# A change to a kernel

A Trainium2 kernel in raw Bass. Each change is traced through the code before it is run; then its result is given, and at the end why.

## The inputs

From the reference program:

~~~python
kernel_name = 'mk_adj_resnorm_d4_adj_r2_ca4e2f'
~~~

The reference program's inputs, by name, type and shape:

~~~text
x: float32 [1354, 256]
adj: float32 [1354, 1354]
L0_gnn_weight: float32 [256, 256]
L1_gnn_W_sa: float32 [256, 256]
L1_gnn_a_sa: float32 [1, 512]
L1_gnn_W_gcnb: float32 [256, 256]
L1_gnn_b_gcnb: float32 [256]
L1_gnn_Wa: float32 [1, 512]
L1_gnn_ba: float32 [1]
L1_gnn_Wb: float32 [1, 512]
L1_gnn_bb: float32 [1]
L2_gnn_W: float32 [256, 256]
L2_gnn_b: float32 [256]
L3_gnn_W_stack: float32 [2, 256, 512]
~~~

## The kernel

This version passes the check below. Parts that the changes do not touch are left out, as marked.

~~~python
from contextlib import ExitStack
import concourse.bass as bass
from concourse import mybir
F32 = mybir.dt.float32
BF16 = mybir.dt.bfloat16
ALU = mybir.AluOpType
ACT = mybir.ActivationFunctionType
AX = mybir.AxisListType
P = 128
BANK = 512
LN_EPS = 1e-5
ATTN_EPS = 1e-5
SLOPE = 0.01
MASKED = -3.0e38
class Count:
    def __init__(self, sem, credit=0):
        self.sem, self.credit = sem, credit
    def done(self, n):
        return n + self.credit
    def room(self, i):
        return i + 1
class Chain:
    def __init__(self, eng, sem, steps, i):
        self.eng, self.sem, self.base, self.steps, self.n = eng, sem, i * steps, steps, 0
    def link(self, ins):
        self.n += 1
        assert self.n <= self.steps
        ins.then_inc(self.sem, 1)
        self.eng.wait_ge(self.sem, self.base + self.n)
def pipeline(eng, tiles, stages, apart=0):
    end = tiles - apart
    deep = max(lag for _, lag in stages)
    def step(s, parity, lo, hi):
        for stage, lag in stages:
            if lo - lag >= 0 and hi - lag < tiles:
                stage(s - lag, (parity - lag) % 2)
    first = deep + (end - deep) % 2
    for s in range(first):
        step(s, s % 2, s, s)
    with eng.Fori(0, (end - first) // 2) as turn:
        for d in range(2):
            step(turn * 2 + (first + d), (first + d) % 2, first, end - 1)
    for s in range(end, tiles + deep):
        step(s, s % 2, s, s)
def gnn_stack(nc, x, adj, w0, w_sa, a_sa, w_gcn, b_gcn, wa, ba, wb, bb, w2, b2, w3, out):
    N, D = x.shape
    T = -(-N // P)
    FULL = N // P
    TAIL = N - FULL * P
    NP = T * P
    KD = D // P
    assert D == 2 * P and T - FULL == 1 and w3.shape[0] == 2
    CH = [(c, min(c + BANK, N)) for c in range(0, N, BANK)]
    EB = BANK // P
    def kk(k):
        return P if k < FULL else TAIL
    ctx = ExitStack()
    with ctx:
        ctx.enter_context(nc.allow_non_contiguous_dma(reason="weight vectors as columns"))
        def sb(name, shape, dt=F32):
            return ctx.enter_context(nc.sbuf_tensor(name, shape, dt))
        def sem(name, credit=0):
            s = Count(ctx.enter_context(nc.semaphore(name)), credit)
            counts.append(s)
            return s
        counts = []
        adjT = sb("adjT", [P, T, NP])
        x_all = sb("x_all", [P, T, D])
        feats = sb("feats", [P, T, 2, D + 2])
        xs = sb("xs", [P, 2, D])
        xTs = sb("xTs", [P, 2, KD, P])
        vbuf = sb("vbuf", [P, 2, D])
        proj_s = sb("proj_s", [P, 2, 2 * D])
        WhTs = sb("WhTs", [P, 2, KD, P])
# ... lines 75 to 87 left out
        nsr = sb("nsr", [P, T, 1])
        nsl = sb("nsl", [P, NP])
# ... lines 90 to 94 left out
        mv = sb("mv", [P, 2, 2])
        veps = sb("veps", [P, 2, 1])
        rstd = sb("rstd", [P, 2, 1])
# ... lines 98 to 105 left out
        SLOT = T * D * 4
        arena = sb("arena", [P, 7 * T * D])
        base = nc.sbuf_base - 7 * SLOT
        def at(name, slot, shape, dt=F32, skip=0):
            return nc.alloc_sbuf_tensor_at(name, shape, dt, offset=base + slot * SLOT + skip)
        adj_rows = at("adj_rows", 0, [P, 2, NP])
        HALF = SLOT // 2
# ... lines 113 to 118 left out
        escore = at("escore", 1, [P, 2, T, P])
# ... lines 120 to 125 left out
        WT = [at("WT0", 0, [P, 2 * KD, NP]), at("WT1", 4, [P, 2 * KD, NP])]
        x1 = at("x1", 6, [P, T, D])
        w0n = at("w0n", 4, [P, KD, D])
        KB = 2 * KD * D
# ... lines 130 to 133 left out
        posT = at("posT", 5, [P, KD, NP], BF16, HALF)
        a_b = at("a_b", 6, [P, 2 * D], F32, 4 * KB)
        dots = at("dots", 6, [P, D], F32, 8 * KB)
        hidden = at("hidden", 2, [P, D])
        h_rest = at("h_rest", 2, [P, D], F32, 4 * D)
        psum = ctx.enter_context(nc.psum_tensor("psum", [P, 8, BANK], F32))
        Wh = [feats[:, :, 0, 0:D], feats[:, :, 1, 0:D]]
        def bank(b, lo_=0, hi_=BANK):
            return psum[:, b, lo_:hi_]
        def bankb(b):
            return psum[:, b, :].bitcast(BF16)
# ... lines 145 to 147 left out
        late_in = sem("late_in")
# ... lines 149 to 156 left out
            def __init__(s, n):
                s.agg_done = sem(n + "_agg_done", 2)
                s.acc_read = sem(n + "_acc_read", 2)
                s.fin_chain = sem(n + "_fin_chain")
                s.var_ready = sem(n + "_var_ready")
                s.rstd_ready = sem(n + "_rstd_ready")
                s.xs_ready = sem(n + "_xs_ready")
                s.x_stored = sem(n + "_x_stored", 2)
                s.xs_turned = sem(n + "_xs_turned", 2)
                s.xT_ready = sem(n + "_xT_ready", 1)
                s.proj_done = sem(n + "_proj_done", 2)
                s.proj_ready = sem(n + "_proj_ready", 1)
        A, B, C, D1, D2 = (Phase(n) for n in ("binary", "attn", "mean", "gat1", "gat2"))
        BANKS_T = -(-T // EB)
# ... lines 171 to 175 left out
        aggz_done, score_chain, pool_chain = sem("aggz_done", 2), sem("score_chain"), sem("pool_chain")
# ... lines 177 to 179 left out
        hid_chain = sem("hid_chain")
        mask_ready = sem("mean_mask_ready")
        class Gat:
            def __init__(s, n):
                s.WhTs_ready = sem(n + "_WhTs_ready")
                s.scores_done = sem(n + "_scores_done", 2)
                s.max_ready = sem(n + "_max_ready", 1)
                s.probs_ready = sem(n + "_probs_ready", 1)
                s.turned = sem(n + "_turned", 2)
                s.probsT_ready = sem(n + "_probsT_ready", 1)
        G = [Gat("g1"), Gat("g2")]
        class Turn:
            def __init__(s, n):
                s.proj_s_ready = sem(n + "_proj_s_ready", 1)
                s.turned = sem(n + "_WT_turned", 2)
                s.WT_ready = sem(n + "_WT_ready", 1)
        TC, TD = Turn("mean"), Turn("gat1")
        block = ctx.enter_context(nc.Block())
        def credits(eng, *cs):
            for c in cs:
                eng.sem_inc(c.sem, c.credit)
        @block.sync
        def _(sp):
            sp.dma_start(x_all[:, 0:FULL, :], x[0:FULL * P, :].rearrange("(t p) d -> p t d", p=P)).then_inc(x_in.sem, 16)
            sp.wait_ge(pads_zero.sem, 1)
            sp.dma_start(x_all[0:64, FULL, :], x[FULL * P:FULL * P + 64, :]).then_inc(x_in.sem, 16)
            sp.dma_start(x_all[64:TAIL, FULL, :], x[FULL * P + 64:N, :]).then_inc(x_in.sem, 16)
            def load_rows(i, p):
                sp.wait_ge(adjT_turned.sem, (i + 1) * BANKS_T)
                sp.dma_start(adj_rows[:, p, 0:N], adj[i * P:(i + 1) * P, :] if isinstance(i, int) else
                             adj[bass.ds(i * P, P), :]).then_inc(adj_in[p].sem, 16)
            with sp.Fori(0, FULL // 2) as pair:
                load_rows(pair * 2, 0)
                load_rows(pair * 2 + 1, 1)
            sp.wait_ge(adjT_turned.sem, (FULL + 1) * BANKS_T)
            sp.dma_start(adj_rows[0:64, 0, 0:N], adj[FULL * P:FULL * P + 64, :]).then_inc(adj_in_tail.sem, 16)
            sp.dma_start(adj_rows[64:TAIL, 0, 0:N], adj[FULL * P + 64:N, :]).then_inc(adj_in_tail.sem, 16)
            def store(i, p):
                sp.wait_ge(D2.xs_ready.sem, D2.xs_ready.done(i + 1))
                sp.dma_start(out[bass.ds(i * P, P), :], xs[:, p, :]).then_inc(out_done[p].sem, 16)
            with sp.Fori(0, FULL // 2) as pair:
                store(pair * 2, 0)
                store(pair * 2 + 1, 1)
            sp.wait_ge(D2.xs_ready.sem, D2.xs_ready.done(T))
            sp.dma_start(out[FULL * P:N, :], xs[0:TAIL, 0, :]).then_inc(out_done[0].sem, 16)
            sp.wait_ge(out_done[0].sem, 16 * (T + 1) // 2 + out_done[0].credit)
            sp.wait_ge(out_done[1].sem, 16 * (T // 2) + out_done[1].credit)
        @block.gpsimd
        def _(pool):
# ... lines 229 to 245 left out
            pool.dma_start(b1b[:, :], b_gcn.partition_broadcast(P)).then_inc(late_in.sem, 16)
            pool.dma_start(b2b[:, :], b2.partition_broadcast(P)).then_inc(late_in.sem, 16)
            pool.dma_start(W2[:, :, :], w2.rearrange("(k p) n -> p k n", p=P)).then_inc(late_in.sem, 16)
            for l in range(2):
                pool.dma_start(W3[:, l, :, :], w3[l].rearrange("(k p) n -> p k n", p=P)).then_inc(late_in.sem, 16)
            pool.wait_ge(consts_ready.sem, 1)
            def rsqrt(ph):
                def stage(i, p):
                    pool.wait_ge(ph.var_ready.sem, ph.var_ready.done(i + 1))
                    nc.gpsimd.tensor_tensor(rstd[:, p, :], veps[:, p, :], nhalf[:, :], ALU.pow).then_inc(ph.rstd_ready.sem, 1)
                return stage
            def store_x(ph, dst):
                def stage(i, p):
                    pool.wait_ge(ph.xs_ready.sem, ph.xs_ready.done(i + 1))
                    nc.gpsimd.tensor_copy(dst[:, bass.ds(i, 1), :], xs[:, p:p + 1, :]).then_inc(ph.x_stored.sem, 1)
                return stage
            pipeline(pool, T, [(rsqrt(A), 1), (store_x(A, x_all), 1)])
            pipeline(pool, T, [(rsqrt(B), 1), (store_x(B, x_all), 1)])
            pipeline(pool, T, [(rsqrt(C), 1), (store_x(C, x_all), 1)])
            def stage_WhT(g, t, wt):
                def stage(i, p):
                    pool.wait_ge(t.WT_ready.sem, t.WT_ready.done(i + 1))
                    pool.wait_ge(g.scores_done.sem, g.scores_done.room(i))
                    nc.gpsimd.tensor_copy(WhTs[:, p, :, :], wt[:, 0:KD, bass.ds(i * P, P)]).then_inc(g.WhTs_ready.sem, 1)
                return stage
            pipeline(pool, T, [(stage_WhT(G[0], TC, WT[0]), 0), (store_x(D1, x1), 2)])
            pipeline(pool, T, [(stage_WhT(G[1], TD, WT[1]), 0), (rsqrt(D2), 2)])
        @block.scalar
        def _(act):
            credits(act, A.xT_ready, B.xT_ready, C.xT_ready, D1.xT_ready, adjT_banks_read,
                    TC.proj_s_ready, TD.proj_s_ready, TC.WT_ready, TD.WT_ready, G[0].probs_ready, G[1].probs_ready)
            act.dma_start(w0n[:, :, :], w0.rearrange("(k p) d -> p k d", p=P)).then_inc(w0_in.sem, 16)
            act.dma_start(W1[:, :, 0:D], w_gcn.rearrange("(k p) n -> p k n", p=P)).then_inc(w_in.sem, 16)
            act.dma_start(W1[:, :, D:2 * D], w_sa.rearrange("(k p) n -> p k n", p=P)).then_inc(w_in.sem, 16)
            act.wait_ge(w0T_ps.sem, 1)
            nc.scalar.activation(w0T[:, :, :], bankb(7)[:, 0:KD * D].rearrange("p (k n) -> p k n", k=KD),
# ... lines 282 to 288 left out
            def xT_evac(ph, b):
                def stage(i, p):
                    act.wait_ge(ph.xs_turned.sem, ph.xs_turned.done(i + 1))
                    act.wait_ge(ph.proj_done.sem, ph.proj_done.room(i))
                    nc.scalar.activation(xTs[:, p, :, :], bank(b, 0, D).rearrange("p (k n) -> p k n", k=KD),
                                         ACT.Copy).then_inc(ph.xT_ready.sem, 1)
                return stage
# ... lines 296 to 304 left out
            def middle_bits(i, p):
                act.wait_ge(rest_ready.sem, i + 1)
                act.wait_ge(A.agg_done.sem, A.agg_done.room(i))
                nc.scalar.activation(mid[:, p, :, :], rest[:, :, :], ACT.Copy).then_inc(mid_ready.sem, 1)
            pipeline(act, T, [(xT_evac(A, 5), 3), (adj_evac, 0), (middle_bits, 0)])
            def copy_adj(i, p):
                if isinstance(i, int) and i == 0:
                    act.wait_ge(adjT_turned.sem, adjT_turned.done(BANKS_T * T))
                act.wait_ge(aggz_done.sem, aggz_done.room(i))
                nc.scalar.activation(adjTs[:, p, :, :], adjT[:, :, bass.ds(i * P, P)], ACT.Copy).then_inc(bprep_adj.sem, 1)
            def exp_scores(i, p):
                act.wait_ge(bprep_score.sem, i + 1)
                act.wait_ge(B.agg_done.sem, B.agg_done.room(i))
                nc.scalar.activation(eT[:, p, :, :], escore[:, p, :, :], ACT.Exp).then_inc(bprep_exp.sem, 1)
            def gates(i, p):
                act.wait_ge(att_in_ready.sem, i + 1)
                nc.scalar.activation(att_t[:, p, :], att_in[:, p, :], ACT.Tanh).then_inc(att_ready.sem, 1)
                act.wait_ge(gate_in_ready.sem, i + 1)
                nc.scalar.activation(vbuf[:, p, :], vbuf[:, p, :], ACT.Tanh, scale=0.5).then_inc(gate_ready.sem, 1)
            pipeline(act, T, [(xT_evac(B, 5), 3), (copy_adj, 0), (exp_scores, 0), (gates, 1)])
            def proj_evac(ph, t, wh):
                def stage(i, p):
                    act.wait_ge(ph.proj_done.sem, ph.proj_done.done(i + 1))
                    act.wait_ge(t.turned.sem, t.turned.room(i))
                    nc.scalar.activation(wh[:, bass.ds(i, 1), :], bank(7, 0, D).unsqueeze(1), ACT.Copy)
                    nc.scalar.activation(proj_s[:, p, :], bank(7), ACT.Copy).then_inc(t.proj_s_ready.sem, 1)
                return stage
            def WT_evac(t, wt, b):
                def stage(i, p):
                    act.wait_ge(t.turned.sem, t.turned.done(i + 1))
                    nc.scalar.activation(wt[:, :, bass.ds(i * P, P)], bank(b).rearrange("p (m n) -> p m n", n=P),
                                         ACT.Copy).then_inc(t.WT_ready.sem, 1)
                return stage
            pipeline(act, T, [(WT_evac(TC, WT[0], 6), 4), (xT_evac(C, 5), 3), (proj_evac(C, TC, Wh[0]), 3)])
            def exp_row(g):
                def stage(i, p):
                    act.wait_ge(g.max_ready.sem, g.max_ready.done(i + 1))
                    act.wait_ge(g.turned.sem, g.turned.room(i))
                    nc.scalar.activation(probs[:, p, 0:N], psum[:, 0:len(CH), :].rearrange("p b n -> p (b n)")[:, 0:N],
                                         ACT.Exp, bias=negmax[:, p, :], accum_out=esum[:, p, :]).then_inc(g.probs_ready.sem, 1)
                return stage
            pipeline(act, T, [(xT_evac(D1, 7), 3), (exp_row(G[0]), 0), (proj_evac(D1, TD, Wh[1]), 3), (WT_evac(TD, WT[1], 7), 3)])
            pipeline(act, T, [(exp_row(G[1]), 0)])
        @block.vector
        def _(dve):
# ... lines 350 to 378 left out
            for half, dst in ((0, nwl), (1, None)):
                for k in range(KD):
                    acc = nwl[:, k:k + 1] if half == 0 else Wcol[:, k, 4:5]
                    nc.vector.tensor_tensor_reduce(out=dots[:, :], in0=W1[:, k, D:2 * D],
                                                   in1=a_b[:, half * D:(half + 1) * D], scale=-1.0, scalar=0.0,
                                                   op0=ALU.mult, op1=ALU.add, accum_out=acc).then_inc(dve_setup.sem, 1)
                    dve.wait_ge(dve_setup.sem, 7 + half * KD + k)
            for k in range(KD):
                nc.vector.tensor_scalar(WLb[:, k, :], WLb[:, k, :], nwl[:, k:k + 1], None, ALU.add)
            nc.vector.tensor_scalar(hbab[:, :], babb[:, :], 0.5, None, ALU.mult).then_inc(cols_ready.sem, 1)
            dve.wait_ge(cols_ready.sem, 1)
            def norm(ph, i, p, c, free):
                c.link(nc.vector.bn_stats(stats[:, p, :], vbuf[:, p, :]))
                nc.vector.memset(idle[:, :], 0.0)
                c.link(nc.vector.bn_aggr(mv[:, p, :], stats[:, p, :]))
                nc.vector.tensor_scalar(veps[:, p, :], mv[:, p, 1:2], LN_EPS, None, ALU.add).then_inc(ph.var_ready.sem, 1)
                free(i, p)
                dve.wait_ge(ph.rstd_ready.sem, i + 1)
                nc.vector.tensor_scalar(xs[:, p, :], vbuf[:, p, :], mv[:, p, 0:1], rstd[:, p, :], ALU.subtract,
                                        ALU.mult).then_inc(ph.xs_ready.sem, 1)
            def xs_free(ph):
                def free(i, p):
                    dve.wait_ge(ph.xs_turned.sem, ph.xs_turned.room(i))
                    dve.wait_ge(ph.x_stored.sem, ph.x_stored.room(i))
                return free
            def rest_bits(i, p):
                if isinstance(i, int) and i == 0:
                    pass
# ... lines 407 to 413 left out
                last.then_inc(rest_ready.sem, 1)
            def lower_bits(i, p):
                dve.wait_ge(mid_ready.sem, i + 1)
                nc.vector.tensor_tensor(lo[:, p, :, :], rest[:, :, :], mid[:, p, :, :], ALU.subtract).then_inc(lo_ready.sem, 1)
            def finish_a(i, p):
                c = Chain(dve, A.fin_chain.sem, 3, i)
                dve.wait_ge(A.agg_done.sem, A.agg_done.done(i + 1))
                ins = nc.vector.scalar_tensor_tensor(out=vbuf[:, p:p + 1, :], in0=bank(3 + p, 0, D).unsqueeze(1), scalar=0.0,
                                                     in1=x_all[:, bass.ds(i, 1), :], op0=ALU.max, op1=ALU.add)
                c.link(ins)
                norm(A, i, p, c, xs_free(A))
            def evac_a(i, p):
                dve.wait_ge(A.proj_done.sem, A.proj_done.done(i + 1))
                nc.vector.tensor_copy(feats[:, bass.ds(i, 1), :, 0:D],
                                      bank(7).rearrange("p (a b n) -> p a b n", a=1, b=2))
                nc.vector.tensor_copy(feats[:, bass.ds(i, 1), 0:1, D:D + 2], bank(6, 0, 2).unsqueeze(1).unsqueeze(1))
                nc.vector.scalar_tensor_tensor(out=hattn[:, bass.ds(i, 1), :], in0=bank(6, 2, 4).unsqueeze(1), scalar=0.5,
                                               in1=hbab[:, :].unsqueeze(1), op0=ALU.mult, op1=ALU.add)
                nc.vector.tensor_copy(nsr[:, bass.ds(i, 1), :], bank(6, 4, 5).unsqueeze(1))
                nc.vector.tensor_copy(nsl[:, bass.ds(i * P, P)], bank(6, P, 2 * P)).then_inc(A.proj_ready.sem, 1)
            pipeline(dve, T, [(rest_bits, 0), (evac_a, 3), (lower_bits, 0), (finish_a, 1)])
            def scores_b(i, p):
                c = Chain(dve, score_chain.sem, 2, i)
                dve.wait_ge(B.agg_done.sem, B.agg_done.room(i))
                c.link(nc.vector.tensor_scalar(escore[:, p, :, :], adjT[:, :, bass.ds(i * P, P)], 0.0, MASKED, ALU.is_equal,
                                               ALU.mult))
                if isinstance(i, int) and i == 0:
                    dve.wait_ge(A.proj_ready.sem, A.proj_ready.done(T))
                for k in range(T):
                    ins = nc.vector.scalar_tensor_tensor(out=escore[:, p, k, :], in0=escore[:, p, k, :], scalar=nsr[:, k, :],
                                                         in1=nsl[:, bass.ds(i * P, P)], op0=ALU.add, op1=ALU.add)
                c.link(ins)
                nc.vector.scalar_tensor_tensor(out=escore[:, p, :, :], in0=escore[:, p, :, :], scalar=SLOPE,
                                               in1=escore[:, p, :, :], op0=ALU.mult, op1=ALU.min).then_inc(bprep_score.sem, 1)
            def finish_b(i, p):
                c = Chain(dve, B.fin_chain.sem, 10, i)
                dve.wait_ge(aggz_done.sem, aggz_done.done(i + 1))
                nc.vector.scalar_tensor_tensor(out=att_in[:, p:p + 1, :], in0=bank(p, D, D + 2).unsqueeze(1), scalar=0.5,
                                               in1=hattn[:, bass.ds(i, 1), :], op0=ALU.mult, op1=ALU.add).then_inc(att_in_ready.sem, 1)
                c.link(nc.vector.tensor_tensor(vbuf[:, p, :], bank(p, 0, D), b1b[:, :], ALU.add))
                dve.wait_ge(att_ready.sem, i + 1)
                c.link(nc.vector.tensor_scalar(att[:, p, :], att_t[:, p, :], 0.5, 0.5, ALU.mult, ALU.add))
                c.link(nc.vector.tensor_scalar(vbuf[:, p, :], vbuf[:, p, :], att[:, p, 1:2], None, ALU.mult))
                dve.wait_ge(B.agg_done.sem, B.agg_done.done(i + 1))
                c.link(nc.vector.tensor_scalar(den[:, p, :], bank(2 + p, D, D + 1), ATTN_EPS, None, ALU.add))
                c.link(nc.vector.reciprocal(rden[:, p, :], den[:, p, :]))
                c.link(nc.vector.tensor_tensor(rden[:, p, :], rden[:, p, :], att[:, p, 0:1], ALU.mult))
                nc.vector.scalar_tensor_tensor(out=vbuf[:, p, :], in0=bank(2 + p, 0, D), scalar=rden[:, p, :], in1=vbuf[:, p, :],
                                               op0=ALU.mult, op1=ALU.add).then_inc(gate_in_ready.sem, 1)
                dve.wait_ge(gate_ready.sem, i + 1)
                c.link(nc.vector.tensor_scalar(vbuf[:, p, :], vbuf[:, p, :], 0.5, 0.5, ALU.mult, ALU.add))
                c.link(nc.vector.tensor_tensor(vbuf[:, p:p + 1, :], vbuf[:, p:p + 1, :], x_all[:, bass.ds(i, 1), :], ALU.add))
                norm(B, i, p, c, xs_free(B))
            def evac_b(i, p):
                c = Chain(dve, hid_chain.sem, 4, i)
                dve.wait_ge(B.proj_done.sem, B.proj_done.done(i + 1))
                nc.vector.tensor_tensor(hidden[:, :], bank(7, 0, D), b2b[:, :], ALU.add).then_inc(B.proj_ready.sem, 1)
                dve.wait_ge(B.proj_ready.sem, B.proj_ready.done(i + 1))
                whole, rest_h = hidden[:, :].unsqueeze(1), h_rest[:, :].unsqueeze(1)
                c.link(nc.vector.tensor_copy(hid[:, bass.ds(i, 1), 0, :], whole))
                c.link(nc.vector.tensor_tensor(rest_h, whole, hid[:, bass.ds(i, 1), 0, :], ALU.subtract))
                c.link(nc.vector.tensor_copy(hid[:, bass.ds(i, 1), 1, :], rest_h))
                c.link(nc.vector.tensor_tensor(hid[:, bass.ds(i, 1), 2, :], rest_h, hid[:, bass.ds(i, 1), 1, :], ALU.subtract))
            dve.wait_ge(late_in.sem, 16 * 5)
            pipeline(dve, T, [(scores_b, 0), (evac_b, 3), (finish_b, 1)])
            def mask(i, p):
                dve.wait_ge(C.agg_done.sem, C.agg_done.room(i))
                nc.vector.tensor_scalar(maskT[:, p, :, :], adjT[:, :, bass.ds(i * P, P)], 0.0, None,
                                        ALU.not_equal).then_inc(mask_ready.sem, 1)
            def degree(i, p):
                c = Chain(dve, deg_chain.sem, 3, i)
                d = deg[:, bass.ds(i, 1)]
                c.link(nc.vector.tensor_scalar(deg_mask[:, :].unsqueeze(1), adjT[:, bass.ds(i, 1), 0:N], 0.0, 0.0,
                                               ALU.not_equal, ALU.add, accum_out=d))
                c.link(nc.vector.tensor_tensor(d, d, pad_deg[:, bass.ds(i, 1)], ALU.add))
                c.link(nc.vector.reciprocal(rdeg[:, bass.ds(i, 1)], d))
            def finish_c(i, p):
                c = Chain(dve, C.fin_chain.sem, 3, i)
                dve.wait_ge(C.agg_done.sem, C.agg_done.done(i + 1))
                r = rdeg[:, bass.ds(i, 1)]
                c.link(nc.vector.scalar_tensor_tensor(out=vbuf[:, p:p + 1, :], in0=bank(3 + p, 0, D).unsqueeze(1), scalar=r,
                                                      in1=x_all[:, bass.ds(i, 1), :], op0=ALU.mult, op1=ALU.add))
                norm(C, i, p, c, xs_free(C))
            pipeline(dve, T, [(mask, 0), (degree, 0), (finish_c, 1)])
            nc.vector.memset(probs[:, :, N:NP], 0.0).then_inc(pads_zero.sem, 1)
            def turn_evac(g):
                def stage(i, p):
                    dve.wait_ge(g.turned.sem, g.turned.done(i + 1))
                    nc.vector.tensor_tensor(probsT[:, p, :, :], psum[:, 3:3 + BANKS_T, :].rearrange("p b (k n) -> p (b k) n", n=P)[:, 0:T, :],
                                            adjT[:, :, bass.ds(i * P, P)], ALU.mult).then_inc(g.probsT_ready.sem, 1)
                return stage
            def row_max(g):
                def stage(i, p):
                    dve.wait_ge(g.scores_done.sem, g.scores_done.done(i + 1))
                    nc.vector.tensor_reduce(negmax[:, p, :], psum[:, 0:len(CH), :].rearrange("p b n -> p (b n)")[:, 0:N], AX.X,
                                            ALU.max, negate=True).then_inc(g.max_ready.sem, 1)
                return stage
            def gat_out(ph, c, i, p, xin):
                dve.wait_ge(ph.agg_done.sem, ph.agg_done.done(i + 1))
                c.link(nc.vector.reciprocal(rden[:, p, :], esum[:, p, :]))
                ins = nc.vector.scalar_tensor_tensor(out=vbuf[:, p:p + 1, :], in0=bank(6, 0, D).unsqueeze(1), scalar=rden[:, p, :],
# ... lines 515 to 517 left out
            def finish_d1(i, p):
                c = Chain(dve, D1.fin_chain.sem, 1, i)
                gat_out(D1, c, i, p, x_all)
                xs_free(D1)(i, p)
                nc.vector.scalar_tensor_tensor(out=xs[:, p, :], in0=vbuf[:, p, :], scalar=SLOPE, in1=vbuf[:, p, :],
                                               op0=ALU.mult, op1=ALU.max).then_inc(D1.xs_ready.sem, 1)
            pipeline(dve, T, [(turn_evac(G[0]), 1), (row_max(G[0]), 0), (finish_d1, 1)])
            def out_free(i, p):
                dve.wait_ge(out_done[p].sem, (i - p) * 8 + 16)
            def finish_d2(i, p):
                c = Chain(dve, D2.fin_chain.sem, 5, i)
                if isinstance(i, int) and i == 0:
                    dve.wait_ge(D1.x_stored.sem, D1.x_stored.done(T))
                gat_out(D2, c, i, p, x1)
                c.link(nc.vector.scalar_tensor_tensor(out=vbuf[:, p, :], in0=vbuf[:, p, :], scalar=SLOPE, in1=vbuf[:, p, :],
                                                      op0=ALU.mult, op1=ALU.max))
                c.link(nc.vector.tensor_tensor(vbuf[:, p:p + 1, :], vbuf[:, p:p + 1, :], x_all[:, bass.ds(i, 1), :], ALU.add))
                norm(D2, i, p, c, out_free)
            pipeline(dve, T, [(turn_evac(G[1]), 1), (row_max(G[1]), 0), (finish_d2, 1)])
        @block.tensor
        def _(pe):
            credits(pe, adjT_turned, aggz_done, TC.turned, TD.turned)
# ... lines 540 to 579 left out
            def turn_x(ph, b, after=None):
                def stage(i, p):
                    pe.wait_ge(ph.xs_ready.sem, i + 1)
                    if after is None:
                        pe.wait_ge(ph.xT_ready.sem, ph.xT_ready.room(i))
                    else:
                        pe.wait_ge(after.WT_ready.sem, after.WT_ready.room(i))
                    for k in range(KD):
                        last = nc.tensor.transpose(bank(b, k * P, (k + 1) * P), xs[:, p, k * P:(k + 1) * P], ident[:, :])
                    last.then_inc(ph.xs_turned.sem, 1)
                return stage
# ... lines 591 to 614 left out
            def agg_z(i, p):
# ... lines 616 to 625 left out
                last.then_inc(aggz_done.sem, 1)
            def agg_h(i, p):
                pe.wait_ge(bprep_exp.sem, i + 1)
                for k in range(T):
                    last = nc.tensor.matmul(bank(2 + p, 0, D + 1), eT[0:kk(k), p, k, :], feats[0:kk(k), k, 1, 0:D + 1],
                                            start=(k == 0), stop=(k == T - 1))
                last.then_inc(B.agg_done.sem, 1)
            def proj_b(i, p):
                pe.wait_ge(B.xT_ready.sem, B.xT_ready.done(i + 1))
                pe.wait_ge(B.proj_ready.sem, B.proj_ready.room(i))
                for k in range(KD):
                    last = nc.tensor.matmul(bank(7, 0, D), xTs[:, p, k, :], W2[:, k, :], start=(k == 0), stop=(k == KD - 1))
                last.then_inc(B.proj_done.sem, 1)
            pipeline(pe, T, [(turn_x(B, 5), 3), (agg_z, 1), (proj_b, 3), (agg_h, 1)])
            def agg_c(i, p):
                if isinstance(i, int) and i == 0:
                    pe.wait_ge(hid_chain.sem, 4 * FULL)
                pe.wait_ge(mask_ready.sem, i + 1)
                if not (isinstance(i, int) and i < 2):
                    pe.wait_ge(C.xs_ready.sem, i - 1)
                for k in range(T):
                    if k == FULL and isinstance(i, int) and i == 0:
                        pe.wait_ge(hid_chain.sem, 4 * T)
                    for part in range(3):
                        last = nc.tensor.matmul(bank(3 + p, 0, D), maskT[0:kk(k), p, k, :], hid[0:kk(k), k, part, :],
                                                start=(k == 0 and part == 0), stop=(k == T - 1 and part == 2))
                last.then_inc(C.agg_done.sem, 1)
            def proj_d(ph, t, l):
                def stage(i, p):
                    pe.wait_ge(ph.xT_ready.sem, ph.xT_ready.done(i + 1))
                    pe.wait_ge(t.proj_s_ready.sem, t.proj_s_ready.room(i))
                    for k in range(KD):
                        last = nc.tensor.matmul(bank(7), xTs[:, p, k, :], W3[:, l, k, :], start=(k == 0), stop=(k == KD - 1))
                    last.then_inc(ph.proj_done.sem, 1)
                return stage
            def turn_w(t, b):
                def stage(i, p):
                    pe.wait_ge(t.proj_s_ready.sem, t.proj_s_ready.done(i + 1))
                    pe.wait_ge(t.WT_ready.sem, t.WT_ready.room(i))
                    for m in range(2 * KD):
                        last = nc.tensor.transpose(bank(b, m * P, (m + 1) * P), proj_s[:, p, m * P:(m + 1) * P], ident[:, :])
                    last.then_inc(t.turned.sem, 1)
                return stage
            pipeline(pe, T, [(turn_w(TC, 6), 4), (turn_x(C, 5), 3), (agg_c, 1), (proj_d(C, TC, 0), 3)])
            def scores(g, wt, t):
                def stage(i, p):
                    pe.wait_ge(g.WhTs_ready.sem, i + 1)
                    pe.wait_ge(g.probs_ready.sem, g.probs_ready.room(i))
                    for b, (c0, c1) in enumerate(CH):
                        if isinstance(i, int) and i == 0:
                            pe.wait_ge(t.WT_ready.sem, t.WT_ready.done(min(c1 // P + 1, T)))
                        for k in range(KD):
                            last = nc.tensor.matmul(bank(b, 0, c1 - c0), WhTs[:, p, k, :], wt[:, KD + k, c0:c1],
                                                    start=(k == 0), stop=(k == KD - 1))
                    last.then_inc(g.scores_done.sem, 1)
                return stage
            def turn_probs(g):
                def stage(i, p):
                    pe.wait_ge(pads_zero.sem, 2)
                    pe.wait_ge(g.probs_ready.sem, g.probs_ready.done(i + 1))
                    pe.wait_ge(g.probsT_ready.sem, g.probsT_ready.room(i))
                    for k in range(T):
                        last = nc.tensor.transpose(bank(3 + k // EB, (k % EB) * P, (k % EB) * P + P),
                                                   probs[:, p, k * P:(k + 1) * P], ident[:, :])
                    last.then_inc(g.turned.sem, 1)
                return stage
            def agg_d(ph, g, wh):
                def stage(i, p):
                    pe.wait_ge(g.probsT_ready.sem, g.probsT_ready.done(i + 1))
                    pe.wait_ge(ph.acc_read.sem, i + 2)
                    for k in range(T):
                        last = nc.tensor.matmul(bank(6, 0, D), probsT[0:kk(k), p, k, :], wh[0:kk(k), k, :],
                                                start=(k == 0), stop=(k == T - 1))
                    last.then_inc(ph.agg_done.sem, 1)
                return stage
            pipeline(pe, T, [(turn_probs(G[0]), 1), (turn_x(D1, 7, TD), 3), (scores(G[0], WT[0], TC), 0), (proj_d(D1, TD, 1), 3),
                             (agg_d(D1, G[0], Wh[0]), 1), (turn_w(TD, 7), 3)])
            pipeline(pe, T, [(turn_probs(G[1]), 1), (scores(G[1], WT[1], TD), 0), (agg_d(D2, G[1], Wh[1]), 1)])
_INS = ['x', 'adj', 'L0_gnn_weight', 'L1_gnn_W_sa', 'L1_gnn_a_sa', 'L1_gnn_W_gcnb', 'L1_gnn_b_gcnb', 'L1_gnn_Wa',
        'L1_gnn_ba', 'L1_gnn_Wb', 'L1_gnn_bb', 'L2_gnn_W', 'L2_gnn_b', 'L3_gnn_W_stack']
def kernel(**inputs):
    import numpy as _np
    import concourse.bacc as _bacc
    from concourse import mybir as _mybir
    from concourse.bass_utils import run_bass_kernel_spmd as _run
    nc = _bacc.Bacc("TRN2", target_bir_lowering=False, num_devices=1)
    arrays, args = {}, []
    for name in _INS:
        a = _np.ascontiguousarray(inputs[name])
        arrays[f"in_{name}_dram"] = a
        args.append(nc.dram_tensor(f"in_{name}_dram", a.shape, _mybir.dt.from_np(a.dtype), kind="ExternalInput").ap())
    out = nc.dram_tensor("out_0_dram", inputs["x"].shape, _mybir.dt.float32, kind="ExternalOutput").ap()
    gnn_stack(nc, *args, out)
    r = _run(nc, [arrays], core_ids=[0])
    return r.results[0]["out_0_dram"]
~~~

## The check

Each version is built for the chip and then run in the instruction-level simulator with its race detector on. The run must end, and the outputs must be finite and agree with the reference within bounds. A version can fail by a data race, a semaphore race, a deadlock, NaN or inf, wrong values, a read of memory that it has not written, or a refusal by the build. The simulator fills memory that was never written with NaN and refuses most reads of bytes that still belong to an earlier tile.

## Change 1, to the kernel above

~~~diff
--- before.py
+++ after.py
@@ -20,14 +20,14 @@
     def room(self, i):
         return i + 1
 class Chain:
-    def __init__(self, eng, sem, steps, i):
-        self.eng, self.sem, self.base, self.steps, self.n = eng, sem, i * steps, steps, 0
+    def __init__(self, eng, sem, steps, i, taken=0):
+        self.eng, self.sem, self.base, self.steps, self.n = eng, sem, i * steps, steps, taken
     def link(self, ins):
         self.n += 1
         assert self.n <= self.steps
         ins.then_inc(self.sem, 1)
         self.eng.wait_ge(self.sem, self.base + self.n)
-def pipeline(eng, tiles, stages, apart=0):
+def pipeline(eng, tiles, stages, apart=0, tail=None, left=(), extra=()):
     end = tiles - apart
     deep = max(lag for _, lag in stages)
     def step(s, parity, lo, hi):
@@ -40,8 +40,14 @@
     with eng.Fori(0, (end - first) // 2) as turn:
         for d in range(2):
             step(turn * 2 + (first + d), (first + d) % 2, first, end - 1)
-    for s in range(end, tiles + deep):
-        step(s, s % 2, s, s)
+    if tail is None:
+        for s in range(end, tiles + deep):
+            step(s, s % 2, s, s)
+    else:
+        due = {(stage, i) for stage, lag in stages for i in range(end - lag, tiles)}
+        assert due == (set(tail) | set(left)) - set(extra)
+        for stage, i in tail:
+            stage(i, i % 2)
 def gnn_stack(nc, x, adj, w0, w_sa, a_sa, w_gcn, b_gcn, wa, ba, wb, bb, w2, b2, w3, out):
     N, D = x.shape
     T = -(-N // P)
@@ -259,9 +265,9 @@
                     pool.wait_ge(ph.xs_ready.sem, ph.xs_ready.done(i + 1))
                     nc.gpsimd.tensor_copy(dst[:, bass.ds(i, 1), :], xs[:, p:p + 1, :]).then_inc(ph.x_stored.sem, 1)
                 return stage
-            pipeline(pool, T, [(rsqrt(A), 1), (store_x(A, x_all), 1)])
-            pipeline(pool, T, [(rsqrt(B), 1), (store_x(B, x_all), 1)])
-            pipeline(pool, T, [(rsqrt(C), 1), (store_x(C, x_all), 1)])
+            pipeline(pool, T, [(rsqrt(A), 2), (store_x(A, x_all), 2)])
+            pipeline(pool, T, [(rsqrt(B), 2), (store_x(B, x_all), 2)])
+            pipeline(pool, T, [(rsqrt(C), 2), (store_x(C, x_all), 2)])
             def stage_WhT(g, t, wt):
                 def stage(i, p):
                     pool.wait_ge(t.WT_ready.sem, t.WT_ready.done(i + 1))
@@ -321,7 +327,9 @@
                 nc.scalar.activation(att_t[:, p, :], att_in[:, p, :], ACT.Tanh).then_inc(att_ready.sem, 1)
                 act.wait_ge(gate_in_ready.sem, i + 1)
                 nc.scalar.activation(vbuf[:, p, :], vbuf[:, p, :], ACT.Tanh, scale=0.5).then_inc(gate_ready.sem, 1)
-            pipeline(act, T, [(xT_evac(B, 5), 3), (copy_adj, 0), (exp_scores, 0), (gates, 1)])
+            xT_b = xT_evac(B, 5)
+            pipeline(act, T, [(copy_adj, 0), (gates, 2), (xT_b, 3), (exp_scores, 0)],
+                     tail=[(xT_b, T - 3), (gates, T - 2), (xT_b, T - 2), (gates, T - 1), (xT_b, T - 1)])
             def proj_evac(ph, t, wh):
                 def stage(i, p):
                     act.wait_ge(ph.proj_done.sem, ph.proj_done.done(i + 1))
@@ -335,7 +343,10 @@
                     nc.scalar.activation(wt[:, :, bass.ds(i * P, P)], bank(b).rearrange("p (m n) -> p m n", n=P),
                                          ACT.Copy).then_inc(t.WT_ready.sem, 1)
                 return stage
-            pipeline(act, T, [(WT_evac(TC, WT[0], 6), 4), (xT_evac(C, 5), 3), (proj_evac(C, TC, Wh[0]), 3)])
+            xT_c, WT_c, proj_c = xT_evac(C, 5), WT_evac(TC, WT[0], 6), proj_evac(C, TC, Wh[0])
+            pipeline(act, T, [(xT_c, 3), (WT_c, 4), (proj_c, 3)],
+                     tail=[(xT_c, T - 3), (WT_c, T - 4), (proj_c, T - 3), (xT_c, T - 2), (WT_c, T - 3), (proj_c, T - 2),
+                           (xT_c, T - 1), (WT_c, T - 2), (proj_c, T - 1), (WT_c, T - 1)])
             def exp_row(g):
                 def stage(i, p):
                     act.wait_ge(g.max_ready.sem, g.max_ready.done(i + 1))
@@ -387,15 +398,18 @@
                 nc.vector.tensor_scalar(WLb[:, k, :], WLb[:, k, :], nwl[:, k:k + 1], None, ALU.add)
             nc.vector.tensor_scalar(hbab[:, :], babb[:, :], 0.5, None, ALU.mult).then_inc(cols_ready.sem, 1)
             dve.wait_ge(cols_ready.sem, 1)
-            def norm(ph, i, p, c, free):
+            def norm_stats(ph, i, p, c):
                 c.link(nc.vector.bn_stats(stats[:, p, :], vbuf[:, p, :]))
                 nc.vector.memset(idle[:, :], 0.0)
                 c.link(nc.vector.bn_aggr(mv[:, p, :], stats[:, p, :]))
                 nc.vector.tensor_scalar(veps[:, p, :], mv[:, p, 1:2], LN_EPS, None, ALU.add).then_inc(ph.var_ready.sem, 1)
-                free(i, p)
-                dve.wait_ge(ph.rstd_ready.sem, i + 1)
-                nc.vector.tensor_scalar(xs[:, p, :], vbuf[:, p, :], mv[:, p, 0:1], rstd[:, p, :], ALU.subtract,
-                                        ALU.mult).then_inc(ph.xs_ready.sem, 1)
+            def norm_apply(ph, free):
+                def stage(i, p):
+                    free(i, p)
+                    dve.wait_ge(ph.rstd_ready.sem, i + 1)
+                    nc.vector.tensor_scalar(xs[:, p, :], vbuf[:, p, :], mv[:, p, 0:1], rstd[:, p, :], ALU.subtract,
+                                            ALU.mult).then_inc(ph.xs_ready.sem, 1)
+                return stage
             def xs_free(ph):
                 def free(i, p):
                     dve.wait_ge(ph.xs_turned.sem, ph.xs_turned.room(i))
@@ -421,7 +435,7 @@
                 ins = nc.vector.scalar_tensor_tensor(out=vbuf[:, p:p + 1, :], in0=bank(3 + p, 0, D).unsqueeze(1), scalar=0.0,
                                                      in1=x_all[:, bass.ds(i, 1), :], op0=ALU.max, op1=ALU.add)
                 c.link(ins)
-                norm(A, i, p, c, xs_free(A))
+                norm_stats(A, i, p, c)
             def evac_a(i, p):
                 dve.wait_ge(A.proj_done.sem, A.proj_done.done(i + 1))
                 nc.vector.tensor_copy(feats[:, bass.ds(i, 1), :, 0:D],
@@ -431,18 +445,31 @@
                                                in1=hbab[:, :].unsqueeze(1), op0=ALU.mult, op1=ALU.add)
                 nc.vector.tensor_copy(nsr[:, bass.ds(i, 1), :], bank(6, 4, 5).unsqueeze(1))
                 nc.vector.tensor_copy(nsl[:, bass.ds(i * P, P)], bank(6, P, 2 * P)).then_inc(A.proj_ready.sem, 1)
-            pipeline(dve, T, [(rest_bits, 0), (evac_a, 3), (lower_bits, 0), (finish_a, 1)])
-            def scores_b(i, p):
+            apply_a = norm_apply(A, xs_free(A))
+            pipeline(dve, T, [(finish_a, 2), (rest_bits, 0), (apply_a, 2), (evac_a, 3), (lower_bits, 0)],
+                     tail=[(finish_a, T - 2), (apply_a, T - 2), (evac_a, T - 3), (finish_a, T - 1), (apply_a, T - 1), (evac_a, T - 2)],
+                     left=[(evac_a, T - 1)])
+            def mask_b(i, p):
                 c = Chain(dve, score_chain.sem, 2, i)
                 dve.wait_ge(B.agg_done.sem, B.agg_done.room(i))
                 c.link(nc.vector.tensor_scalar(escore[:, p, :, :], adjT[:, :, bass.ds(i * P, P)], 0.0, MASKED, ALU.is_equal,
                                                ALU.mult))
+            def add_scores(i, p, ks):
+                for k in ks:
+                    last = nc.vector.scalar_tensor_tensor(out=escore[:, p, k, :], in0=escore[:, p, k, :], scalar=nsr[:, k, :],
+                                                          in1=nsl[:, bass.ds(i * P, P)], op0=ALU.add, op1=ALU.add)
+                return last
+            def scores_b(i, p):
+                mask_b(i, p)
                 if isinstance(i, int) and i == 0:
+                    dve.wait_ge(A.proj_ready.sem, A.proj_ready.done(FULL))
+                    add_scores(i, p, range(FULL))
+                    evac_a(T - 1, (T - 1) % 2)
                     dve.wait_ge(A.proj_ready.sem, A.proj_ready.done(T))
-                for k in range(T):
-                    ins = nc.vector.scalar_tensor_tensor(out=escore[:, p, k, :], in0=escore[:, p, k, :], scalar=nsr[:, k, :],
-                                                         in1=nsl[:, bass.ds(i * P, P)], op0=ALU.add, op1=ALU.add)
-                c.link(ins)
+                    last = add_scores(i, p, [FULL])
+                else:
+                    last = add_scores(i, p, range(T))
+                Chain(dve, score_chain.sem, 2, i, 1).link(last)
                 nc.vector.scalar_tensor_tensor(out=escore[:, p, :, :], in0=escore[:, p, :, :], scalar=SLOPE,
                                                in1=escore[:, p, :, :], op0=ALU.mult, op1=ALU.min).then_inc(bprep_score.sem, 1)
             def finish_b(i, p):
@@ -460,10 +487,12 @@
                 c.link(nc.vector.tensor_tensor(rden[:, p, :], rden[:, p, :], att[:, p, 0:1], ALU.mult))
                 nc.vector.scalar_tensor_tensor(out=vbuf[:, p, :], in0=bank(2 + p, 0, D), scalar=rden[:, p, :], in1=vbuf[:, p, :],
                                                op0=ALU.mult, op1=ALU.add).then_inc(gate_in_ready.sem, 1)
+            def finish_b2(i, p):
+                c = Chain(dve, B.fin_chain.sem, 10, i, 6)
                 dve.wait_ge(gate_ready.sem, i + 1)
                 c.link(nc.vector.tensor_scalar(vbuf[:, p, :], vbuf[:, p, :], 0.5, 0.5, ALU.mult, ALU.add))
                 c.link(nc.vector.tensor_tensor(vbuf[:, p:p + 1, :], vbuf[:, p:p + 1, :], x_all[:, bass.ds(i, 1), :], ALU.add))
-                norm(B, i, p, c, xs_free(B))
+                norm_stats(B, i, p, c)
             def evac_b(i, p):
                 c = Chain(dve, hid_chain.sem, 4, i)
                 dve.wait_ge(B.proj_done.sem, B.proj_done.done(i + 1))
@@ -475,7 +504,10 @@
                 c.link(nc.vector.tensor_copy(hid[:, bass.ds(i, 1), 1, :], rest_h))
                 c.link(nc.vector.tensor_tensor(hid[:, bass.ds(i, 1), 2, :], rest_h, hid[:, bass.ds(i, 1), 1, :], ALU.subtract))
             dve.wait_ge(late_in.sem, 16 * 5)
-            pipeline(dve, T, [(scores_b, 0), (evac_b, 3), (finish_b, 1)])
+            apply_b = norm_apply(B, xs_free(B))
+            pipeline(dve, T, [(finish_b, 2), (scores_b, 0), (finish_b2, 2), (evac_b, 3), (apply_b, 2)],
+                     tail=[(finish_b, T - 2), (finish_b2, T - 2), (apply_b, T - 2), (evac_b, T - 3), (evac_b, T - 2),
+                           (finish_b, T - 1), (finish_b2, T - 1), (apply_b, T - 1), (evac_b, T - 1)])
             def mask(i, p):
                 dve.wait_ge(C.agg_done.sem, C.agg_done.room(i))
                 nc.vector.tensor_scalar(maskT[:, p, :, :], adjT[:, :, bass.ds(i * P, P)], 0.0, None,
@@ -493,8 +525,9 @@
                 r = rdeg[:, bass.ds(i, 1)]
                 c.link(nc.vector.scalar_tensor_tensor(out=vbuf[:, p:p + 1, :], in0=bank(3 + p, 0, D).unsqueeze(1), scalar=r,
                                                       in1=x_all[:, bass.ds(i, 1), :], op0=ALU.mult, op1=ALU.add))
-                norm(C, i, p, c, xs_free(C))
-            pipeline(dve, T, [(mask, 0), (degree, 0), (finish_c, 1)])
+                norm_stats(C, i, p, c)
+            apply_c = norm_apply(C, xs_free(C))
+            pipeline(dve, T, [(finish_c, 2), (mask, 0), (apply_c, 2), (degree, 0)])
             nc.vector.memset(probs[:, :, N:NP], 0.0).then_inc(pads_zero.sem, 1)
             def turn_evac(g):
                 def stage(i, p):
@@ -532,8 +565,9 @@
                 c.link(nc.vector.scalar_tensor_tensor(out=vbuf[:, p, :], in0=vbuf[:, p, :], scalar=SLOPE, in1=vbuf[:, p, :],
                                                       op0=ALU.mult, op1=ALU.max))
                 c.link(nc.vector.tensor_tensor(vbuf[:, p:p + 1, :], vbuf[:, p:p + 1, :], x_all[:, bass.ds(i, 1), :], ALU.add))
-                norm(D2, i, p, c, out_free)
-            pipeline(dve, T, [(turn_evac(G[1]), 1), (row_max(G[1]), 0), (finish_d2, 1)])
+                norm_stats(D2, i, p, c)
+            apply_d = norm_apply(D2, out_free)
+            pipeline(dve, T, [(turn_evac(G[1]), 1), (row_max(G[1]), 0), (finish_d2, 1), (apply_d, 1)])
         @block.tensor
         def _(pe):
             credits(pe, adjT_turned, aggz_done, TC.turned, TD.turned)
@@ -636,20 +670,27 @@
                 for k in range(KD):
                     last = nc.tensor.matmul(bank(7, 0, D), xTs[:, p, k, :], W2[:, k, :], start=(k == 0), stop=(k == KD - 1))
                 last.then_inc(B.proj_done.sem, 1)
-            pipeline(pe, T, [(turn_x(B, 5), 3), (agg_z, 1), (proj_b, 3), (agg_h, 1)])
-            def agg_c(i, p):
-                if isinstance(i, int) and i == 0:
-                    pe.wait_ge(hid_chain.sem, 4 * FULL)
+            def agg_c(i, p, ks=None):
+                first_tile = isinstance(i, int) and i == 0
                 pe.wait_ge(mask_ready.sem, i + 1)
                 if not (isinstance(i, int) and i < 2):
                     pe.wait_ge(C.xs_ready.sem, i - 1)
-                for k in range(T):
-                    if k == FULL and isinstance(i, int) and i == 0:
-                        pe.wait_ge(hid_chain.sem, 4 * T)
+                if first_tile and ks is None:
+                    ks = range(T - 3, T)
+                for k in range(T) if ks is None else ks:
+                    if first_tile:
+                        pe.wait_ge(hid_chain.sem, 4 * (k + 1))
                     for part in range(3):
                         last = nc.tensor.matmul(bank(3 + p, 0, D), maskT[0:kk(k), p, k, :], hid[0:kk(k), k, part, :],
                                                 start=(k == 0 and part == 0), stop=(k == T - 1 and part == 2))
-                last.then_inc(C.agg_done.sem, 1)
+                if k == T - 1:
+                    last.then_inc(C.agg_done.sem, 1)
+            turn_b = turn_x(B, 5)
+            def agg_c_start(i, p):
+                agg_c(0, 0, range(T - 3))
+            pipeline(pe, T, [(turn_b, 3), (agg_z, 1), (proj_b, 3), (agg_h, 1)],
+                     tail=[(turn_b, T - 3), (agg_z, T - 1), (proj_b, T - 3), (agg_h, T - 1), (turn_b, T - 2), (proj_b, T - 2),
+                           (agg_c_start, 0), (turn_b, T - 1), (proj_b, T - 1)], extra=[(agg_c_start, 0)])
             def proj_d(ph, t, l):
                 def stage(i, p):
                     pe.wait_ge(ph.xT_ready.sem, ph.xT_ready.done(i + 1))
@@ -666,19 +707,38 @@
                         last = nc.tensor.transpose(bank(b, m * P, (m + 1) * P), proj_s[:, p, m * P:(m + 1) * P], ident[:, :])
                     last.then_inc(t.turned.sem, 1)
                 return stage
-            pipeline(pe, T, [(turn_w(TC, 6), 4), (turn_x(C, 5), 3), (agg_c, 1), (proj_d(C, TC, 0), 3)])
-            def scores(g, wt, t):
-                def stage(i, p):
-                    pe.wait_ge(g.WhTs_ready.sem, i + 1)
-                    pe.wait_ge(g.probs_ready.sem, g.probs_ready.room(i))
-                    for b, (c0, c1) in enumerate(CH):
-                        if isinstance(i, int) and i == 0:
-                            pe.wait_ge(t.WT_ready.sem, t.WT_ready.done(min(c1 // P + 1, T)))
-                        for k in range(KD):
-                            last = nc.tensor.matmul(bank(b, 0, c1 - c0), WhTs[:, p, k, :], wt[:, KD + k, c0:c1],
-                                                    start=(k == 0), stop=(k == KD - 1))
-                    last.then_inc(g.scores_done.sem, 1)
-                return stage
+            class scores:
+                def __init__(self, g, wt, t):
+                    self.g, self.wt, self.t = g, wt, t
+                def chunk(self, b, i, p):
+                    c0, c1 = CH[b]
+                    if isinstance(i, int) and i == 0:
+                        self_last = min(-(-c1 // P), T)
+                        pe.wait_ge(self.t.WT_ready.sem, self.t.WT_ready.done(self_last))
+                    for k in range(KD):
+                        last = nc.tensor.matmul(bank(b, 0, c1 - c0), WhTs[:, p, k, :], self.wt[:, KD + k, c0:c1],
+                                                start=(k == 0), stop=(k == KD - 1))
+                    return last
+                def start0(self, i, p):
+                    pe.wait_ge(self.g.WhTs_ready.sem, 1)
+                    self.chunk(0, 0, 0)
+                def start1(self, i, p):
+                    self.chunk(1, 0, 0)
+                def __call__(self, i, p):
+                    if isinstance(i, int) and i == 0:
+                        self.chunk(2, i, p).then_inc(self.g.scores_done.sem, 1)
+                        return
+                    pe.wait_ge(self.g.WhTs_ready.sem, i + 1)
+                    pe.wait_ge(self.g.probs_ready.sem, self.g.probs_ready.room(i))
+                    for b in range(len(CH)):
+                        last = self.chunk(b, i, p)
+                    last.then_inc(self.g.scores_done.sem, 1)
+            turn_xc, turn_wc, proj_c = turn_x(C, 5), turn_w(TC, 6), proj_d(C, TC, 0)
+            scores_1 = scores(G[0], WT[0], TC)
+            pipeline(pe, T, [(turn_xc, 3), (agg_c, 1), (turn_wc, 4), (proj_c, 3)],
+                     tail=[(turn_xc, T - 3), (agg_c, T - 1), (turn_wc, T - 4), (proj_c, T - 3), (turn_xc, T - 2), (turn_wc, T - 3),
+                           (proj_c, T - 2), (turn_xc, T - 1), (turn_wc, T - 2), (scores_1.start0, 0), (proj_c, T - 1),
+                           (scores_1.start1, 0), (turn_wc, T - 1)], extra=[(scores_1.start0, 0), (scores_1.start1, 0)])
             def turn_probs(g):
                 def stage(i, p):
                     pe.wait_ge(pads_zero.sem, 2)
@@ -698,9 +758,15 @@
                                                 start=(k == 0), stop=(k == T - 1))
                     last.then_inc(ph.agg_done.sem, 1)
                 return stage
-            pipeline(pe, T, [(turn_probs(G[0]), 1), (turn_x(D1, 7, TD), 3), (scores(G[0], WT[0], TC), 0), (proj_d(D1, TD, 1), 3),
-                             (agg_d(D1, G[0], Wh[0]), 1), (turn_w(TD, 7), 3)])
-            pipeline(pe, T, [(turn_probs(G[1]), 1), (scores(G[1], WT[1], TD), 0), (agg_d(D2, G[1], Wh[1]), 1)])
+            turn_xd, turn_wd, proj_d1 = turn_x(D1, 7, TD), turn_w(TD, 7), proj_d(D1, TD, 1)
+            turn_p1, agg_d1 = turn_probs(G[0]), agg_d(D1, G[0], Wh[0])
+            scores_2 = scores(G[1], WT[1], TD)
+            pipeline(pe, T, [(turn_p1, 1), (turn_xd, 3), (scores_1, 0), (proj_d1, 3), (agg_d1, 1), (turn_wd, 3)],
+                     tail=[(turn_p1, T - 1), (turn_xd, T - 3), (proj_d1, T - 3), (agg_d1, T - 1), (turn_wd, T - 3),
+                           (turn_xd, T - 2), (scores_2.start0, 0), (proj_d1, T - 2), (turn_wd, T - 2),
+                           (turn_xd, T - 1), (proj_d1, T - 1), (scores_2.start1, 0), (turn_wd, T - 1)],
+                     extra=[(scores_2.start0, 0), (scores_2.start1, 0)])
+            pipeline(pe, T, [(turn_probs(G[1]), 1), (scores_2, 0), (agg_d(D2, G[1], Wh[1]), 1)])
 _INS = ['x', 'adj', 'L0_gnn_weight', 'L1_gnn_W_sa', 'L1_gnn_a_sa', 'L1_gnn_W_gcnb', 'L1_gnn_b_gcnb', 'L1_gnn_Wa',
         'L1_gnn_ba', 'L1_gnn_Wb', 'L1_gnn_bb', 'L2_gnn_W', 'L2_gnn_b', 'L3_gnn_W_stack']
 def kernel(**inputs):
~~~

### Trace

1. Hunks in order.
- `Chain` gains `taken`; `pipeline` gains `tail`, `left`, `extra` and an assert.
- Pool: `rsqrt`/`store_x` lag 2 for A, B, C.
- ACT: B reordered, `gates` lag 2, tail; C reordered, tail.
- DVE: `norm` split into `norm_stats` and `norm_apply` (`xs`, `rstd_ready`, `xs_ready`).
- DVE A: finish lag 2; `evac_a(T-1)` moved into `scores_b(0)` (banks 6, 7, `nsr`, `nsl`, `score_chain`).
- DVE B: `finish_b` split at `gate_ready`, lag 2; C lag 2; D2 split.
- PE: `agg_c(0)` split across the B tail (bank 3, `hid_chain`, `mask_ready`); phase C reordered.
- PE: `scores` becomes a class; chunks 0 and 1 of tile 0 move into the previous tails (banks 0, 1, `WT_ready`, `WhTs_ready`).

2. Shapes. `len(CH)` banks sit below bank 3 and `adj_rows[64:TAIL, 0]` uses slot 0, so FULL=8, T=9, N between 1089 and 1151, CH=(0,512),(512,1024),(1024,N). Deep 2: first=3, loop 3..8. Deep 3: first=3. Deep 4: first=5, loop 5..8. With end=9 every tail set equals `due`: PE B lists turn_b 6-8, agg_z 8, proj_b 6-8, agg_h 8; ACT C lists xT 6-8, WT 5-8, proj 6-8; DVE A lists evac 6, 7 plus `left` 8. The asserts hold.

3. Chain counts. `finish_b` has six links, `finish_b2` starts at `taken` 6 and adds 2+2, total 10. `scores_b` gives one link in `mask_b` and a second with `taken` 1. Values `base + n` are as before.

4. Does phase B deadlock? DVE step s: finish_b(s-2), scores_b(s), finish_b2(s-2), evac_b(s-3), apply_b(s-2). ACT: copy_adj(s), gates(s-2), xT_b(s-3), exp(s). PE step s: turn_b(s-3), agg_z(s-1), proj_b(s-3), agg_h(s-1). `finish_b(s-2)` needs agg_h(s-2) at PE step s-1, which needs exp at ACT step s-2, and gates(s-2) at ACT step s, behind copy_adj(s) needing agg_z(s-2). `mask_b(s)` waits `B.agg_done` ≥ s+1 with credit 2, so agg_h(s-2). `evac_b(s-3)` needs proj_b at PE step s, behind turn_b(s-3) (apply at DVE step s-1), agg_z(s-1) and xT_b(s-3) behind gates(s-2), fed earlier in DVE step s. Tails: ACT xT6, gates7, xT7, gates8, xT8 against DVE finish7, apply7, evac6, evac7, finish8: proj_b(7) needs xT7 and evac6, both earlier. `agg_z` is partly left out, as are `agg_a`, `proj_a`, `rest_bits`, so phase A's PE waits are not traced.

5. Does `agg_c_start` in the PE B tail block DVE's B tail? It waits `mask_ready` ≥ 1, and `mask(0)` runs in DVE's phase C, after `evac_b(8)`. `evac_b(8)` waits `B.proj_done.done(9)`, raised by `proj_b(8)`. The PE tail reads `(agg_c_start, 0), (turn_b, T - 1), (proj_b, T - 1)`: proj_b(8) is queued behind `agg_c_start`.

6. Testing that cycle line by line. PE: `agg_c(0, 0, range(T - 3))` begins with `pe.wait_ge(mask_ready.sem, i + 1)`, value 1, unconditional. `mask_ready = sem("mean_mask_ready")` has credit 0, and the printed `credits` calls do not name it; a credit of 0 would add nothing. The only printed increment is in `mask`: `.then_inc(mask_ready.sem, 1)`. `mask` appears only in `pipeline(dve, T, [(finish_c, 2), (mask, 0), (apply_c, 2), (degree, 0)])`, issued after the B pipeline whose tail ends with `(evac_b, T - 1)`.

7. The DVE side. `evac_b(8)`: `dve.wait_ge(B.proj_done.sem, B.proj_done.done(i + 1))` is 9 + credit 2 = 11. With the credit of 2 and proj_b(0..7) the semaphore reaches 10. The eleventh count comes from proj_b(8), which PE issues only after passing the `mask_ready` wait. The Trainium skill, page "PSUM — Partial Sum Buffer", states that the Vector queue is strict FIFO and that matmuls start in program order, so `mask(0)` cannot pass the blocked wait and proj_b(8) cannot pass PE's. PE waits for `mask_ready` ≥ 1 while DVE waits for `B.proj_done` ≥ 11, on every schedule. In the passing code `agg_c(0)` came after all of PE's phase B, so proj_b(8) was already issued.

8. Is anything met before that point? Phase A on DVE: finish_a(s-2) reads bank 3+p, and PE's agg_a(s) reuses it; the guard for that lies in left-out lines. `xs` slot p: `apply(i)` still calls `free`, waiting `xs_turned` and `x_stored` room, so reuse stays ordered. `vbuf[:, p]`: finish(i+2) overwrites it after apply(i) with several linked DVE instructions between.

9. The moved `evac_a(8)`. It reads banks 7 and 6 after `A.proj_done.done(9)`. PE's next write of bank 7 is proj_b(0), behind xT_b(0), turn_b(0) and apply_b(0), which DVE issues after `scores_b(0)`; `A.proj_ready.done(T)` is waited there, so the read has completed. `feats[:, 8]` is read by agg_h(0) after `bprep_exp`, which follows `bprep_score`, raised after that wait. `agg_z(0)` also may read `feats`, and its waits are left out; if it waits on `A.proj_ready`, `scores_b(0)` needs nothing from it, so no cycle. The two `add_scores` calls wait done(8) before k=0..7 and done(9) before k=8.

10. Banks 2+p in B: agg_h(i) waits exp(i), behind scores_b(i), now issued after finish_b(i-2) in the same step. The bank read there increments `gate_in_ready`, which gates(i-2) waits on ACT before exp(i) in step i; the reuse is ordered.

11. Beyond the hang. `scores_1.start0` needs `WhTs_ready` 1 and `WT_ready.done(4)`, both reachable; start1 needs done(8), WT_c(7), after turn_wc(7) and proj_c(8) on ACT's list order WT_c 7 precedes proj_c 8, reachable. `scores_2.start0` writes bank 0 after turn_p1(8), which waited exp_row(8). `scores_2.start1` needs `TD.WT_ready.done(8)`, tile 7, issued earlier. These are never reached if step 7 holds.

12. Weighing. The cycle `mask_ready` / `B.proj_done` rests wholly on printed lines and is certain on every schedule. A race in phase A or around `agg_z` would come earlier but depends on left-out lines and is only possible. The forecast is a deadlock at the end of phase B, PE stopped in `agg_c_start` and DVE in `evac_b(8)`.

Verdict before the run: it deadlocks (chance of passing: 2 in 100).

### Result

The version deadlocked.

~~~text
DeadlockException: Deadlock detected!
simulate(): machine quiescent with 12 timeline(s) still parked — deadlock:
  Core 0: PE waits for DVE, DVE waits for PE.
  The program has branches, so an instruction said to be still to come may never run.
  Core 0: PE is stuck at I-2945 (EventSemaphore, just before kernel.py:684): mean_mask_ready (Sem197) is 0 and must be >= 1. DVE I-1782 (TensorScalarPtr, kernel.py:513) would add 1, but comes 6 instructions after I-1771, where DVE is stuck; 4 more instructions would add to it.
  Core 0: DVE is stuck at I-1771 (TensorTensor, kernel.py:499): attn_proj_done (Sem144) is 12 and must be >= 13. PE I-2984 (Matmult, kernel.py:671) would add 1, but comes 30 instructions after I-2945, where PE is stuck.
  Core 0: ACT is stuck at I-717 (EventSemaphore, just before kernel.py:299): attn_xs_turned (Sem142) is 12 and must
~~~

## Trying a fix

Steps 5 to 7 found this cycle. PE needs `mean_mask_ready` 1, DVE `attn_proj_done` 13 and has 12; so T is 11, not the trace's 9, and the missing count is `proj_b(10)`. Queueing it first supplies it; moving `mask(0)` earlier would rest on `maskT`'s left-out placement.

~~~diff
--- before.py
+++ after.py
@@ -691,5 +691,5 @@
             pipeline(pe, T, [(turn_b, 3), (agg_z, 1), (proj_b, 3), (agg_h, 1)],
                      tail=[(turn_b, T - 3), (agg_z, T - 1), (proj_b, T - 3), (agg_h, T - 1), (turn_b, T - 2), (proj_b, T - 2),
-                           (agg_c_start, 0), (turn_b, T - 1), (proj_b, T - 1)], extra=[(agg_c_start, 0)])
+                           (turn_b, T - 1), (proj_b, T - 1), (agg_c_start, 0)], extra=[(agg_c_start, 0)])
             def proj_d(ph, t, l):
                 def stage(i, p):
~~~

With `proj_b(10)` ahead of `agg_c_start`, `evac_b(10)` can finish and DVE reaches `mask(0)`, which also comes after the last read of bank 3 in phase B. The tail set is unchanged, so its assert holds. The early `scores` chunks have reachable waits at T = 11. The remaining risk is a fault in phases C to D2, which the hang hid, especially over buffers whose placement is left out. Chance of passing: 84 in 100.

The patched version passed the check.

The patched version passed, which confirms that the order of PE's B tail was the fault; it was not run on a chip. The patch cures it and gives up the early start: `agg_c_start` now directly precedes the rest of `agg_c(0)`, with `mask(0)` still behind all of `evac_b`, so this split overlaps nothing. The pass shows no hidden fault in the later phases. No other printed place needs mending.

## Why change 1 failed

An in-order engine must not wait for an increment whose producer first waits for work queued behind that wait. Before the change, `agg_c(0)` and its wait stood after all of PE's phase B, so this could not arise. A chip would hang too (not run): the Trainium skill, page "PSUM — Partial Sum Buffer", states that the Vector queue is strict FIFO and matmuls keep program order.

The trace in hindsight. Steps 5 to 7 decided it, by the right cause. Step 2 guessed shapes: "FULL=8, T=9, N between 1089 and 1151" is false, and so is "end=9"; T=end=11, FULL=10, N 1345 to 1407, loops ending at 10. This carried on:
- Step 7: "9 + credit 2 = 11" is 13; "reaches 10" is 12, from proj_b(0..9); the missing count is the thirteenth, from proj_b(10).
- Steps 2, 4, 5, 7 and 12: tail tiles 6, 7, 8 are 8, 9, 10; "WT 5-8" in step 2 is 7-10; `B.proj_done.done(9)` in step 5 is done(11).
- Step 9: "done(9)" is done(11); "done(8)" is done(10); `evac_a(8)`, `feats[:, 8]` and k=8 are tile 10, and k=0..7 is k=0..9.
- Step 11: "turn_p1(8)" and "exp_row(8)" are tile 10; the failing version never reached them, the patched version did and passed.

Steps 4, 8 and 9 rested on left-out lines; the simulator reached the end of phase B with no earlier fault reported, and the patched version ran to its end. No second fault showed.

To carry over. When a stage of the next phase is pulled into an engine's pipeline tail, find the increment for each of its waits and check that the producing engine issues it before any wait that depends, directly or through another engine, on work queued behind the pulled stage.
